# Encoder with spectral embedding, Nyström attention, ternary feed-forward and second attention

A Trainium2 kernel in raw Bass, and a series of changes to it. Each change is traced through the code, then its result is given.

The kernel runs four stages in turn, each an `nc.Block` whose engines are ordered only by hand-written semaphores. The first loads inputs and builds the token activations `h`; the second loops over `NB` = 16 batches, computes the landmark softmax on 128 landmarks and stores it to `k2_dram`, keeping each batch's largest column sum in `cmax`. The third loads that matrix back into `k2`, runs `LAST` = 5 Newton iterations per half of the heads with `ey`, `e2`, `gu` and `ya`, and adds the attention result to `h`. The fourth runs the feed-forward part, a second attention and the output layer, and stores `res` to `out`. Scratch buffers are opened on a per-stage `tmp` stack and given back when the stage ends, so each stage's waits must cover its DMAs.

## The inputs

The reference program's inputs, by name, type and shape:

~~~text
x: int32 [16, 256]
L0_tok_emb_table: float32 [64, 179]
L0_tok_proj_w: float32 [77, 2112]
L0_tok_proj_b: float32 [77]
L0_tok_window: float32 [64]
L0_attn_Wq: float32 [256, 256]
L0_attn_bq: float32 [256]
L0_attn_Wk: float32 [256, 256]
L0_attn_bk: float32 [256]
L0_attn_Wv: float32 [256, 256]
L0_attn_bv: float32 [256]
L0_ffn_weight: float32 [256, 256]
L1_attn_Wq: float32 [16, 16, 256]
L1_attn_bq: float32 [16, 16]
L1_attn_Wk: float32 [16, 16, 256]
L1_attn_bk: float32 [16, 16]
L1_attn_Wv: float32 [16, 16, 256]
L1_attn_bv: float32 [16, 16]
L1_ffn_w_freq_real: float32 [256, 256]
L1_ffn_w_freq_imag: float32 [256, 256]
L1_ffn_bias: float32 [256]
~~~

## The kernel

This version passes the check below. Parts that the changes do not touch are left out, as marked.

~~~python
from contextlib import ExitStack
import numpy as np
import concourse.bass as bass
from concourse import mybir
F32 = mybir.dt.float32
BF16 = mybir.dt.bfloat16
I32 = mybir.dt.int32
ALU = mybir.AluOpType
ACT = mybir.ActivationFunctionType
AX = mybir.AxisListType
P = 128
NB, L, D = 16, 256, 256
NT = L // P
NK = D // P
H, HD = 16, 16
SLOT = 32
J = P // SLOT
G = H // J
ONE = HD
M = 128
V, NFFT = 64, 64
NFR = L // NFFT + 1
NFQ = NFFT // 2 + 1
PAIRS = NB * NFR // 2
DE = 179
DS = D - DE
EPS = 1e-5
ITERS = 6
U, NU = 2, 4
EW = P + HD
NEG = -1e30
def build(nc, t):
    ctx = ExitStack()
    with ctx:
        def sb(name, shape, dt=F32, where=None):
            return (where or ctx).enter_context(nc.sbuf_tensor(name, shape, dt))
        def sem(name):
            return ctx.enter_context(nc.semaphore(name))
        k2_dram = nc.dram_tensor("k2_scratch", [NB, P, H * M], F32, kind="Internal").ap()
# ... lines 40 to 61 left out
        ps = ctx.enter_context(nc.psum_tensor("ps", [P, 8, 512], F32))
        def bank(n, k=1):
            return ps[:, n, :] if k == 1 else ps[:, n:n + k, :]
        class Steps:
            def __init__(self, per):
                self.per, self.n = per, 0
            def next(self, b=0):
                self.n += 1
                return b * self.per + self.n
            def end(self):
                assert self.n == self.per, self.n
        with ExitStack() as tmp:
# ... lines 74 to 83 left out
            mag = sb("mag", [P, PAIRS, NFQ], F32, tmp)
            live = sb("live", [P, PAIRS, NFQ], F32, tmp)
            wp = sb("wp", [P, NFQ, DS], F32, tmp)
            emb = sb("emb", [V, DE], F32, tmp)
            interp = sb("interp", [PAIRS + 1, 2, NB * L], F32, tmp)
            proj = sb("proj", [PAIRS + 1, 2, DS], F32, tmp)
            fw = sb("fw", [P, NK, D], F32, tmp)
            habs = sb("habs", [P, 1], F32, tmp)
            hsum = sb("hsum", [P, 1], F32, tmp)
            hs = sb("hs", [P, 3], F32, tmp)
            neg = sb("neg", [P, NK, D], F32, tmp)
            cs = sb("cs", [P, 3, NK, D], F32, tmp)
            wri = sb("wri", [P, 2, NK, D], F32, tmp)
# ... lines 97 to 106 left out
            FPB = PAIRS // 8
            NTILE = NB * NT
            with nc.Block() as block:
                @block.sync
                def _(sp):
                    for dst, src in ((ids_fr[:], t["ids_fr"]), (iota_r[:], t["iota"].partition_broadcast(NFFT)),
                                     (iota_c[:], t["iota_c"]), (dft[:], t["dft"]), (window[:], t["window"])):
                        sp.dma_start(dst, src).then_inc(in_ids, 16)
                    for dst, src in ((wp[:], t["wp"]), (emb[:], t["emb"]), (interp[:], t["interp"]),
                                     (proj[PAIRS:PAIRS + 1, 0, :], t["proj_b"]), (proj[PAIRS:PAIRS + 1, 1, :], t["zero"])):
                        sp.dma_start(dst, src).then_inc(in_tok, 16)
                    for dst, src in ((ident[:], t["ident"]), (pairing[:], t["pairing"]), (half[:], t["half"]),
                                     (mask[:], t["mask"]), (identb[:], t["identb"])):
                        sp.dma_start(dst, src).then_inc(in_rest, 16)
                    sp.wait_ge(in_rest, 16 * (5 + 6 * 2 + 1))
                @block.gpsimd
                def _(pool):
                    pool.wait_ge(habs_ready, 1)
                    pool.partition_all_reduce(hsum[:], habs[:], P, bass.bass_isa.ReduceOp.add).then_inc(hsum_ready, 1)
                @block.scalar
                def _(act):
                    act.dma_start(ids_all[:], t["ids"].partition_broadcast(V)).then_inc(in_ids, 16)
                    act.dma_start(fw[:], t["fw"]).then_inc(in_ffn, 16)
                    act.dma_start(cs[:], t["cs"]).then_inc(in_fft, 16)
                    act.dma_start(wri[:], t["wri"]).then_inc(in_fft, 16)
                    for n in range(2):
                        for dst, name in ((wq, "wq"), (wk, "wk"), (wv, "wv"), (bq, "bq"), (bk, "bk")):
                            act.dma_start(dst[n][:], t[f"{name}{n}"]).then_inc(in_rest, 16)
                        act.dma_start(bv[n][:], t[f"bv{n}"].partition_broadcast(P)).then_inc(in_rest, 16)
                    act.dma_start(bf[:], t["bf"].partition_broadcast(P)).then_inc(in_rest, 16)
                    for n in range(8):
                        act.wait_ge(spec_ready, n + 1)
                        act.activation(sq[:, n * FPB:(n + 1) * FPB, :],
                                       bank(n)[:, 0:FPB * 2 * NFQ].rearrange("p (a f) -> p a f", a=FPB),
                                       ACT.Square).then_inc(sq_ready, 1)
                    act.wait_ge(m2_ready, 1)
                    act.activation(mag[:], mag[:], ACT.Sqrt).then_inc(root_ready, 1)
                    act.wait_ge(pr_ps, 1)
                    act.activation(prT[:], bank(0, 4).rearrange("p (a k) n -> p a k n", a=2)[:, :, :, 0:D],
                                   ACT.Copy).then_inc(pr_ready, 1)
                    act.wait_ge(wf_ps, 1)
                    act.activation(wf[:], bank(4, 2)[:, :, 0:D], ACT.Copy, scale=1.0 / D).then_inc(wf_done, 1)
                @block.vector
                def _(dve):
                    s = Steps(7)
                    dve.wait_ge(in_ids, 16 * 6)
                    dve.tensor_scalar(dftw[:], dft[:].rearrange("n a f -> n (a f)"), window[:, 0:1], None,
                                      ALU.mult).then_inc(dft_ready, 1)
                    dve.tensor_tensor(hot_fr[:], ids_fr[:].unsqueeze(2).to_broadcast([NFFT, 2 * PAIRS, V]),
                                      iota_r[:].unsqueeze(1).to_broadcast([NFFT, 2 * PAIRS, V]),
                                      ALU.is_equal).then_inc(hot_fr_ready, 1)
                    dve.tensor_scalar(hotT[:], ids_all[:], iota_c[:, 0:1], None, ALU.is_equal).then_inc(hotT_ready, 1)
                    dve.wait_ge(in_ffn, 16)
                    dve.tensor_reduce(habs[:], fw[:].rearrange("p k n -> p (k n)"), axis=AX.X, op=ALU.add,
                                      apply_absolute_value=True).then_inc(habs_ready, 1)
                    dve.wait_ge(sq_ready, 8)
                    dve.tensor_tensor(mag[:], sq[:, :, 0:NFQ], sq[:, :, NFQ:2 * NFQ], ALU.add).then_inc(ffn_step, 1)
                    dve.wait_ge(ffn_step, s.next())
                    dve.tensor_scalar(live[:], mag[:], 0.0, None, ALU.is_gt).then_inc(ffn_step, 1)
                    dve.wait_ge(ffn_step, s.next())
                    dve.tensor_scalar(mag[:], mag[:], 1e-34, None, ALU.max).then_inc(m2_ready, 1)
                    dve.wait_ge(root_ready, 1)
                    dve.tensor_tensor(mag[:], mag[:], live[:], ALU.mult).then_inc(mag_ready, 1)
                    dve.wait_ge(proj_ps, 1)
                    dve.tensor_copy(proj[0:PAIRS, :, :], bank(0, 2)[0:PAIRS, :, 0:DS]).then_inc(proj_ready, 1)
                    dve.wait_ge(hsum_ready, 1)
                    dve.tensor_scalar(hs[:, 0:1], hsum[:], 1.0 / (D * D), EPS, ALU.mult, ALU.max).then_inc(ffn_step, 1)
                    dve.wait_ge(ffn_step, s.next())
                    dve.tensor_scalar(hs[:, 1:2], hs[:, 0:1], 0.5, None, ALU.mult).then_inc(ffn_step, 1)
                    dve.wait_ge(ffn_step, s.next())
                    dve.tensor_scalar(hs[:, 2:3], hs[:, 0:1], -0.5, None, ALU.mult).then_inc(ffn_step, 1)
                    dve.wait_ge(ffn_step, s.next())
                    dve.tensor_scalar(wt[:], fw[:], hs[:, 1:2], hs[:, 0:1], ALU.is_gt, ALU.mult).then_inc(ffn_step, 1)
                    dve.wait_ge(ffn_step, s.next())
                    dve.tensor_scalar(neg[:], fw[:], hs[:, 2:3], hs[:, 0:1], ALU.is_lt, ALU.mult).then_inc(ffn_step, 1)
                    dve.wait_ge(ffn_step, s.next())
                    dve.tensor_tensor(wt[:], wt[:], neg[:], ALU.subtract)
                    for n in range(NTILE // 4):
                        dve.wait_ge(tok_ps, n + 1)
                        b0 = 2 * (n % 2)
                        dve.tensor_copy(h[:, 4 * n:4 * n + 4, :].rearrange("p (a c) d -> p a (c d)", a=2),
                                        bank(4 + b0, 2)).then_inc(tok_done, 1)
                    s.end()
                @block.tensor
# ... lines 191 to 241 left out
        def ln_statistics(dve, b, chain, s, ready):
            for i in range(NT):
                dve.bn_stats(stats[:, i, :], h[:, b * NT + i, :]).then_inc(chain, 1)
                n = s.next(b)
            dve.wait_ge(chain, n)
            dve.tensor_copy(passed[:], half[:])
            for i in range(NT):
                dve.bn_aggr(mv[:, i, :], stats[:, i, :]).then_inc(ready, 1)
        def ln_rstd(pool, q, statistics, chain, ready):
            pool.wait_ge(statistics, q * NT + NT)
            pool.tensor_tensor(rstd[:], mv[:, :, 1], half[:, 2:4], ALU.add).then_inc(chain, 1)
            pool.wait_ge(chain, q + 1)
            pool.tensor_tensor(rstd[:], rstd[:], half[:, 0:2], ALU.pow).then_inc(ready, 1)
        def ln_scale(dve, b, q, rstd_ready, ready):
            dve.wait_ge(rstd_ready, q + 1)
            for i in range(NT):
                dve.tensor_scalar(y[:, i, :], h[:, b * NT + i, :], mv[:, i, 0:1], rstd[:, i:i + 1],
                                  ALU.subtract, ALU.mult).then_inc(ready, 1)
        def slotted(ap, width):
            return ap.rearrange("p (h w) -> p h w", w=width)
# ... lines 262 to 267 left out
        def transpose_y(pe, ready):
            for k in range(NK):
                for i in range(NT):
                    last = pe.transpose(bank(4)[:, k * L + i * P:k * L + (i + 1) * P], y[:, i, k * P:(k + 1) * P],
                                        ident[:])
            last.then_inc(ready, 1)
# ... lines 274 to 285 left out
        def attention_out(dve, b, xo_ps, chain, s, done):
            dve.wait_ge(xo_ps, b + 1)
            out = bank(2, 2).rearrange("p t (h s) -> p t h s", s=SLOT)
            dve.reciprocal(xden[:], out[:, :, :, ONE]).then_inc(chain, 1)
            dve.wait_ge(chain, s.next(b))
            dve.tensor_tensor(xo[:].rearrange("p t (h d) -> p t h d", d=HD), out[:, :, :, 0:HD],
                              xden[:].unsqueeze(3).to_broadcast([P, NT, H, HD]), ALU.mult).then_inc(chain, 1)
            dve.wait_ge(chain, s.next(b))
            dve.tensor_tensor(h[:, bass.ds(b * NT, NT), :], h[:, bass.ds(b * NT, NT), :], xo[:],
                              ALU.add).then_inc(done, 1)
        def heads_to_tokens(pe, ready):
            for i in range(NT):
                for g in range(G):
                    last = pe.transpose(bank(2 + i)[:, g * P:(g + 1) * P], xT[:, g, i * P:(i + 1) * P], ident[:])
            last.then_inc(ready, 1)
        def values(dve, n, done):
            for i in range(NT):
                dve.tensor_tensor(va[:, i, :, 0:HD], slotted(bank(5)[:, i * D:(i + 1) * D], HD),
                                  slotted(bv[n][:], HD), ALU.add).then_inc(done, 1)
        with ExitStack() as tmp:
            yTm = sb("yTm", [P, NK, M], F32, tmp)
# ... lines 307 to 323 left out
            with nc.Block() as block:
                @block.vector
                def _(dve):
                    dve.memset(ones[:], 1.0).then_inc(ones_done, 1)
                    with dve.Fori(0, NB) as b:
                        s = Steps(3)
                        ln_statistics(dve, b, dve_step, s, ln_stat)
                        ln_scale(dve, b, b, ln_rstd_done, y_done)
                        for ps_ready, n, out, bias, done in ((q_ps, 5, qlm, bq[0], q_done), (k_ps, 6, klm, bk[0], k_done)):
                            dve.wait_ge(ps_ready, b + 1)
                            dve.tensor_tensor(out[:], bank(n).rearrange("p (g m) -> p g m", g=G),
                                              bias[:].unsqueeze(2).to_broadcast([P, G, M]), ALU.add).then_inc(done, 1)
                        dve.wait_ge(s_ps, b + 1)
                        dve.tensor_reduce(nmax[:], bank(0, 4).rearrange("p j (g m) -> p (j g) m", m=M), axis=AX.X,
                                          op=ALU.max, negate=True).then_inc(dve_step, 1)
                        dve.wait_ge(dve_step, s.next(b))
                        dve.tensor_scalar(nbias[:], nmax[:], 0.25, None, ALU.mult).then_inc(max_done, 1)
                        dve.wait_ge(exp_done, b * H + H)
                        dve.reciprocal(rinv[:], rsum[:]).then_inc(rinv_done, 1)
                        dve.wait_ge(col_ps, b + 1)
                        dve.tensor_reduce(cmax[:, bass.ds(b, 1)], bank(4, 4).rearrange("p j n -> p (j n)"), axis=AX.X,
                                          op=ALU.max).then_inc(col_done, 1)
                        s.end()
                    dve.wait_ge(col_done, NB)
                    dve.tensor_reduce(msum[:], cmax[:], axis=AX.X, op=ALU.max).then_inc(dve_step, 1)
                    dve.wait_ge(dve_step, 3 * NB + 1)
                    dve.reciprocal(minv[:, 1:2], msum[:]).then_inc(dve_step, 1)
                    dve.wait_ge(dve_step, 3 * NB + 2)
                    dve.tensor_scalar(minv[:, 0:1], minv[:, 1:2], -1.0, None, ALU.mult)
                @block.gpsimd
                def _(pool):
                    with pool.Fori(0, NB) as b:
                        ln_rstd(pool, b, ln_stat, pool_step, ln_rstd_done)
                        pool.wait_ge(rinv_done, b + 1)
                        pool.wait_ge(k2_stored, b * 16)
                        pool.tensor_tensor(k2[:], pe2[:], rinv[:].unsqueeze(2).to_broadcast([P, H, M]),
                                           ALU.mult).then_inc(k2_done, 1)
                @block.scalar
                def _(act):
                    with act.Fori(0, NB) as b:
                        act.wait_ge(yTm_ps, b + 1)
                        act.activation(yTm[:].rearrange("p k m -> p (k m)"), bank(4)[:, 0:NK * M], ACT.Copy).then_inc(yTm_done, 1)
                        act.wait_ge(max_done, b + 1)
                        for i in range(H):
                            act.activation(pe2[:, i, :], bank(i // G)[:, (i % G) * M:(i % G + 1) * M], ACT.Exp,
                                           bias=nbias[:, i:i + 1], scale=0.25,
                                           accum_out=rsum[:, i:i + 1]).then_inc(exp_done, 1)
                @block.sync
                def _(sp):
                    with sp.Fori(0, NB) as b:
                        sp.wait_ge(k2_done, b + 1)
                        sp.dma_start(k2_dram[b], k2[:].rearrange("p h m -> p (h m)")).then_inc(k2_stored, 16)
                    sp.wait_ge(k2_stored, 16 * NB)
                @block.tensor
                def _(pe):
                    pe.wait_ge(ones_done, 1)
                    with pe.Fori(0, NB) as b:
                        pe.wait_ge(y_done, b * NT + NT)
                        pe.wait_ge(col_done, b)
                        for k in range(NK):
                            for i in range(NT):
                                last = pe.matmul(bank(4)[:, k * M + i * P // 2:k * M + (i + 1) * P // 2],
                                                 y[:, i, k * P:(k + 1) * P], pairing[:], start=True, stop=True)
                        last.then_inc(yTm_ps, 1)
                        pe.wait_ge(yTm_done, b + 1)
                        for n, w, done in ((5, wq[0], q_ps), (6, wk[0], k_ps)):
                            for g in range(G):
                                for k in range(NK):
                                    last = pe.matmul(bank(n)[:, g * M:(g + 1) * M], w[:, k, g * P:(g + 1) * P],
                                                     yTm[:, k, :], start=k == 0, stop=k == NK - 1)
                            last.then_inc(done, 1)
                        pe.wait_ge(q_done, b + 1)
                        pe.wait_ge(k_done, b + 1)
                        pe.wait_ge(exp_done, b * H)
                        for g in range(G):
                            for j in range(J):
                                rows = slice(SLOT * j, SLOT * (j + 1))
                                last = pe.matmul(bank(j)[:, g * M:(g + 1) * M], qlm[rows, g, :], klm[rows, g, :],
                                                 start=True, stop=True)
                        last.then_inc(s_ps, 1)
                        pe.wait_ge(k2_done, b + 1)
                        for j in range(J):
                            last = pe.matmul(bank(4 + j), ones[:], k2[:, j * G:(j + 1) * G, :].rearrange("p g m -> p (g m)"),
                                             start=True, stop=True)
                        last.then_inc(col_ps, 1)
        with ExitStack() as tmp:
# ... lines 410 to 420 left out
            e2 = sb("e2", [P, NU, U, EW], F32, tmp)
            ya = sb("ya", [P, NU, U, HD], F32, tmp)
            zc = sb("zc", [P, H, SLOT], F32, tmp)
            names = ("thin_copied", "ln_stat", "ln_rstd_done", "y_done", "dve_step", "pool_step", "yT_ps", "yT_done", "qkv_ps",
                     "q_done", "k_done", "v_done", "qs_done", "ks_done", "s_ps", "mcol_done", "mrow_ps", "aug_done",
                     "st_ps", "exp_done", "yn_ps", "yn_done", "k2_loaded", "k2T_ps", "k2T_done", "kk_ps",
                     "e0_done", "sq_ps", "sq_act", "sq_dve", "cu_ps", "cu_act", "cu_dve", "thin_ps", "thin_done",
                     "z_ps", "z_done", "x_ps", "xT_done", "xo_ps", "h_done", "clear")
            (thin_copied, ln_stat, ln_rstd_done, y_done, dve_step, pool_step, yT_ps, yT_done, qkv_ps, q_done, k_done, v_done,
             qs_done, ks_done, s_ps, mcol_done, mrow_ps, aug_done, st_ps, exp_done, yn_ps, yn_done, k2_loaded,
             k2T_ps, k2T_done, kk_ps, e0_done, sq_ps, sq_act, sq_dve, cu_ps, cu_act, cu_dve, thin_ps, thin_done,
             z_ps, z_done, x_ps, xT_done, xo_ps, h_done, clear) = (sem("ny_" + n) for n in names)
            LAST = ITERS - 1
            def norm_y(dve, b, g, s):
                dve.wait_ge(yn_ps, b * G + g + 1)
                out = slotted(bank(4 * (g % 2) + 1)[:, 0:J * SLOT], SLOT)
                dve.reciprocal(den[:, g * J:(g + 1) * J], out[:, :, ONE]).then_inc(dve_step, 1)
                dve.wait_ge(dve_step, s.next(b))
                dve.tensor_tensor(yn[:, g * J:(g + 1) * J, :], out[:, :, 0:HD],
                                  den[:, g * J:(g + 1) * J].unsqueeze(2).to_broadcast([P, J, HD]),
                                  ALU.mult).then_inc(yn_done, 1)
            def prod(a):
                return bank(4 + a).rearrange("p (i n) -> p i n", i=U)
            def turn(b, half_, k=0):
                return (b * 2 + half_) * (LAST * NU) + k * NU
            with nc.Block() as block:
                @block.sync
                def _(sp):
                    with sp.Fori(0, NB) as b:
                        sp.wait_ge(z_ps, b)
                        sp.dma_start(k2[:].rearrange("p h m -> p (h m)"), k2_dram[b]).then_inc(k2_loaded, 16)
                    sp.wait_ge(k2_loaded, 16 * NB)
                @block.gpsimd
                def _(pool):
                    pool.memset(mcol[:], 0.0).then_inc(clear, 1)
                    pool.memset(va[:], 0.0).then_inc(clear, 1)
                    pool.memset(zc[:], 0.0).then_inc(clear, 1)
                    pool.wait_ge(clear, 3)
                    pool.memset(va[:, :, :, ONE:ONE + 1], 1.0).then_inc(clear, 1)
                    pool.memset(zc[:, :, ONE:ONE + 1], 1.0).then_inc(clear, 1)
                    with pool.Fori(0, NB) as b:
                        ln_rstd(pool, b, ln_stat, pool_step, ln_rstd_done)
                        pool.wait_ge(k_done, b * G + G)
                        pair = kT[:].rearrange("p g (m two) -> p g m two", two=2)
                        pool.tensor_tensor(ks[:], pair[:, :, :, 0], pair[:, :, :, 1], ALU.add).then_inc(ks_done, 1)
                @block.scalar
                def _(act):
                    with act.Fori(0, NB) as b:
                        act.wait_ge(yT_ps, b + 1)
                        act.activation(yT[:].rearrange("p k m -> p (k m)"), bank(4), ACT.Copy).then_inc(yT_done, 1)
                        act.wait_ge(qkv_ps, b * 3 + 2)
                        for g in range(G):
                            act.activation(kT[:, g, :], bank(2 + g // 2)[:, (g % 2) * L:(g % 2 + 1) * L], ACT.Identity,
                                           bias=bk[0][:, g:g + 1]).then_inc(k_done, 1)
                        for g in range(G):
                            act.wait_ge(st_ps, b * G + g + 1)
                            act.activation(p3[:, g % 2], bank(4 * (g % 2), 4)[:, :, 0:L], ACT.Exp, scale=0.125).then_inc(exp_done, 1)
                            act.activation(p1[:, g * J:(g + 1) * J, :], bank(4 * (g % 2), 4)[:, :, L:2 * L], ACT.Exp,
                                           scale=0.125).then_inc(exp_done, 1)
                        for n in range(2):
                            act.wait_ge(k2T_ps, b * 2 + n + 1)
                            act.activation(k2T[:, 8 * n:8 * n + 8, :], bank(2 * n, 2).rearrange("p a (i m) -> p (a i) m", m=M),
                                           ACT.Copy).then_inc(k2T_done, 1)
                        for half_ in range(2):
                            for k in range(LAST):
                                for a in range(NU):
                                    act.wait_ge(sq_ps, turn(b, half_, k) + a + 1)
                                    act.activation(e2[:, a], prod(a)[:, :, 0:EW], ACT.Copy).then_inc(sq_act, 1)
                                for a in range(NU):
                                    act.wait_ge(cu_ps, turn(b, half_, k) + a + 1)
                                    act.activation(ey[:, a], prod(a)[:, :, 0:EW], ACT.Copy, scale=0.25).then_inc(cu_act, 1)
                        act.wait_ge(x_ps, b + 1)
                        act.activation(xT[:], bank(0, 2).rearrange("p a (i n) -> p (a i) n", i=2), ACT.Copy).then_inc(xT_done, 1)
                @block.vector
                def _(dve):
                    dve.wait_ge(clear, 5)
                    with dve.Fori(0, NB) as b:
# ... lines 498 to 501 left out
                        dve.tensor_tensor(qT[:], bank(0, 2).rearrange("p a (i n) -> p (a i) n", i=2),
                                          bq[0][:].unsqueeze(2).to_broadcast([P, G, L]), ALU.add).then_inc(q_done, 1)
                        dve.wait_ge(qkv_ps, b * 3 + 3)
                        values(dve, 0, v_done)
                        dve.wait_ge(q_done, b + 1)
                        pair = qT[:].rearrange("p g (m two) -> p g m two", two=2)
                        dve.tensor_tensor(qs[:], pair[:, :, :, 0], pair[:, :, :, 1], ALU.add).then_inc(qs_done, 1)
                        for g in range(G):
                            a = g % 2
# ... lines 511 to 516 left out
                            dve.wait_ge(mrow_ps, b * G + g + 1)
                            dve.tensor_tensor(qs[:, g, :], bank(4 * a)[:, 0:M], qs[:, g, :], ALU.add).then_inc(aug_done, 1)
                            dve.scalar_tensor_tensor(qT[:, g, :], bank(4 * a)[:, M:M + L], 0.5, qT[:, g, :],
                                                     ALU.mult, ALU.add).then_inc(aug_done, 1)
                            if g >= 1:
                                norm_y(dve, b, g - 1, s)
                        norm_y(dve, b, G - 1, s)
                        for half_ in range(2):
                            for a in range(NU):
                                heads = slice((half_ * NU + a) * U, (half_ * NU + a + 1) * U)
                                dve.wait_ge(kk_ps, (b * 2 + half_) * NU + a + 1)
                                dve.scalar_tensor_tensor(ey[:, a, :, 0:P], prod(a)[:, :, 0:P], minv[:, 0:1],
                                                         ident[:].unsqueeze(1).to_broadcast([P, U, P]), ALU.mult, ALU.add)
                                dve.tensor_copy(ey[:, a, :, P:EW], yn[:, heads, :]).then_inc(e0_done, 1)
                            for k in range(LAST):
                                for a in range(NU):
                                    dve.wait_ge(sq_act, turn(b, half_, k) + a + 1)
                                    dve.tensor_tensor(ya[:, a], ey[:, a, :, P:EW], e2[:, a, :, P:EW], ALU.add)
                                    dve.scalar_tensor_tensor(gu[:, a, :, P:EW], e2[:, a, :, P:EW], 0.25, ey[:, a, :, P:EW],
                                                             ALU.mult, ALU.add)
                                    dve.scalar_tensor_tensor(gu[:, a, :, 0:P], ey[:, a, :, 0:P], 3.0, e2[:, a, :, 0:P],
                                                             ALU.mult, ALU.add).then_inc(sq_dve, 1)
                                for a in range(NU):
                                    dve.wait_ge(cu_act, turn(b, half_, k) + a + 1)
                                    dve.wait_ge(sq_dve, turn(b, half_, k) + a + 1)
                                    dve.scalar_tensor_tensor(ey[:, a, :, P:EW], ey[:, a, :, P:EW], 4.0, ya[:, a],
                                                             ALU.mult, ALU.add).then_inc(cu_dve, 1)
                            for r, c in ((0, 1.0), (1, 1.0), (2, 0.25)):
                                for a in range(NU):
                                    acc = yn[:, (half_ * NU + a) * U:(half_ * NU + a + 1) * U, :]
                                    dve.wait_ge(thin_ps, ((b * 2 + half_) * 3 + r) * NU + a + 1)
                                    if r < 2:
                                        dve.tensor_copy(gu[:, a, :, r * HD:(r + 1) * HD],
                                                        prod(a)[:, :, r * HD:(r + 1) * HD]).then_inc(thin_copied, 1)
                                    dve.scalar_tensor_tensor(acc, prod(a)[:, :, r * HD:(r + 1) * HD], c,
                                                             ey[:, a, :, P:EW] if r == 0 else acc,
                                                             ALU.mult, ALU.add).then_inc(thin_done, 1)
                        dve.wait_ge(z_ps, b + 1)
                        dve.tensor_scalar(zc[:, :, 0:HD], slotted(bank(4)[:, 0:H * HD], HD), minv[:, 1:2], None,
                                          ALU.mult).then_inc(z_done, 1)
                        attention_out(dve, b, xo_ps, dve_step, s, h_done)
                        s.end()
                @block.tensor
                def _(pe):
                    pe.wait_ge(clear, 5)
                    with pe.Fori(0, NB) as b:
# ... lines 563 to 579 left out
                        def maxima_to_rows(g):
                            pe.wait_ge(mcol_done, b * G + g + 1)
                            for c in range(3):
                                last = pe.transpose(bank(4 * (g % 2))[:, c * P:(c + 1) * P], mcol[:, g % 2, c, :], ident[:])
                            last.then_inc(mrow_ps, 1)
# ... lines 585 to 593 left out
                        def kernel3_values(g):
                            pe.wait_ge(exp_done, (b * G + g + 1) * 2)
                            for j in range(J):
                                for i in range(NT):
# ... lines 598 to 627 left out
                        for half_ in range(2):
# ... lines 629 to 636 left out
                            for k in range(LAST):
                                for a in range(NU):
# ... lines 639 to 642 left out
                                    for i in range(U):
                                        last = pe.matmul(prod(a)[:, i, 0:EW], ey[:, a, i, 0:P], ey[:, a, i, :],
                                                         start=True, stop=True)
                                    last.then_inc(sq_ps, 1)
                                for a in range(NU):
                                    pe.wait_ge(sq_dve, turn(b, half_, k) + a + 1)
                                    for i in range(U):
                                        last = pe.matmul(prod(a)[:, i, 0:EW], e2[:, a, i, 0:P], gu[:, a, i, :],
                                                         start=True, stop=True)
                                    last.then_inc(cu_ps, 1)
                            for r in range(3):
                                for a in range(NU):
                                    if r == 0:
                                        pe.wait_ge(cu_dve, turn(b, half_, LAST - 1) + a + 1)
                                    else:
                                        pe.wait_ge(thin_done, ((b * 2 + half_) * 3 + r - 1) * NU + a + 1)
                                    for i in range(U):
                                        rhs = ey[:, a, i, P:EW] if r == 0 else gu[:, a, i, (r - 1) * HD:r * HD]
                                        last = pe.matmul(prod(a)[:, i, r * HD:(r + 1) * HD], ey[:, a, i, 0:P], rhs,
                                                         start=True, stop=True)
                                    last.then_inc(thin_ps, 1)
                        pe.wait_ge(thin_done, (b + 1) * (6 * NU))
                        for g in range(G):
                            for j in range(J):
                                last = pe.matmul(bank(4)[:, (g * J + j) * HD:(g * J + j + 1) * HD], k2[:, j * G + g, :],
                                                 yn[:, g * J + j, :], start=True, stop=True)
                        last.then_inc(z_ps, 1)
                        pe.wait_ge(z_done, b + 1)
                        for g in range(G):
# ... lines 672 to 677 left out
        with ExitStack() as tmp:
# ... lines 679 to 687 left out
             k_done, v_done, s_ps, mcol_done, mrow_ps, aug_done, st_ps, exp_done, pv_ps, xT_done, xo_ps, h_done,
             clear, four_ps, res_done, stored) = (sem("tl_" + n) for n in names)
            NLN = 3
            with nc.Block() as block:
                @block.sync
                def _(sp):
                    with sp.Fori(0, NB) as b:
                        sp.wait_ge(res_done, b + 1)
                        sp.dma_start(t["out"][b].rearrange("(t p) d -> p t d", p=P), res[:]).then_inc(stored, 16)
                    sp.wait_ge(stored, 16 * NB)
                @block.gpsimd
                def _(pool):
                    pool.memset(mcol[:], 0.0).then_inc(clear, 1)
                    with pool.Fori(0, NB) as b:
                        for i in range(NLN):
                            ln_rstd(pool, b * NLN + i, ln_stat, pool_step, ln_rstd_done)
                @block.scalar
                def _(act):
                    with act.Fori(0, NB) as b:
                        def copy_yT(i):
                            act.wait_ge(yT_ps, b * NLN + i + 1)
                            act.activation(yT[:].rearrange("p k m -> p (k m)"), bank(4), ACT.Copy).then_inc(yT_done, 1)
                        def exponentials(g):
                            act.wait_ge(st_ps, b * G + g + 1)
                            act.activation(pT[:, g % 2], bank(4 * (g % 2), 4)[:, :, 0:W3], ACT.Exp,
                                           scale=0.25).then_inc(exp_done, 1)
                        def copy_out(g):
                            act.wait_ge(pv_ps, b * G + g + 1)
                            act.activation(xT[:, g, :], bank(4 * (g % 2) + 1)[:, 0:L], ACT.Copy).then_inc(xT_done, 1)
                        copy_yT(0)
                        copy_yT(1)
                        act.wait_ge(qkv_ps, b * 3 + 2)
                        for g in range(G):
                            act.activation(kT[:, g, :], bank(2 + g // 2)[:, (g % 2) * L:(g % 2 + 1) * L], ACT.Identity,
                                           bias=bk[1][:, g:g + 1]).then_inc(k_done, 1)
                        exponentials(0)
                        exponentials(1)
                        copy_out(0)
                        copy_out(1)
                        exponentials(2)
                        copy_out(2)
                        exponentials(3)
                        copy_out(3)
                        copy_yT(2)
                @block.vector
                def _(dve):
                    dve.wait_ge(clear, 1)
                    with dve.Fori(0, NB) as b:
                        s = Steps(3 * NT + 2 + 2)
                        rows = bass.ds(b * NT, NT)
                        ln_statistics(dve, b, dve_step, s, ln_stat)
                        ln_scale(dve, b, b * NLN, ln_rstd_done, y_done)
                        dve.wait_ge(ffn_ps, b + 1)
                        dve.tensor_tensor(h[:, rows, :], h[:, rows, :], bank(5).rearrange("p (t d) -> p t d", t=NT),
                                          ALU.add).then_inc(dve_step, 1)
                        dve.wait_ge(dve_step, s.next(b))
                        dve.tensor_copy(passed[:], half[:])
                        ln_statistics(dve, b, dve_step, s, ln_stat)
                        ln_scale(dve, b, b * NLN + 1, ln_rstd_done, y_done)
                        dve.wait_ge(qkv_ps, b * 3 + 1)
                        dve.tensor_tensor(qT[:], bank(0, 2).rearrange("p a (i n) -> p (a i) n", i=2),
                                          bq[1][:].unsqueeze(2).to_broadcast([P, G, L]), ALU.add).then_inc(q_done, 1)
                        dve.wait_ge(qkv_ps, b * 3 + 3)
                        values(dve, 1, v_done)
                        for g in range(G):
                            a = g % 2
                            dve.wait_ge(s_ps, b * G + g + 1)
                            cols = mcol[:, a].rearrange("p c (j s) -> p j c s", s=SLOT)[:, :, :, ONE]
                            dve.tensor_reduce(cols[:, :, 0], bank(4 * a, 4)[:, :, 0:P], axis=AX.X, op=ALU.max, negate=True)
                            dve.tensor_reduce(cols[:, :, 1], bank(4 * a, 4)[:, :, P:W3], axis=AX.X, op=ALU.max,
                                              negate=True).then_inc(mcol_done, 1)
                            dve.wait_ge(mrow_ps, b * G + g + 1)
                            dve.tensor_tensor(qT[:, g, :], bank(4 * a)[:, 0:L], qT[:, g, :], ALU.add).then_inc(aug_done, 1)
                        attention_out(dve, b, xo_ps, dve_step, s, h_done)
                        dve.wait_ge(h_done, b + 1)
                        dve.tensor_copy(passed[:], half[:])
                        ln_statistics(dve, b, dve_step, s, ln_stat)
                        ln_scale(dve, b, b * NLN + 2, ln_rstd_done, y_done)
                        dve.wait_ge(stored, b * 16)
                        dve.tensor_tensor(res[:], h[:, rows, :], bf[:].unsqueeze(1).to_broadcast([P, NT, D]),
                                          ALU.add).then_inc(dve_step, 1)
                        dve.wait_ge(dve_step, s.next(b))
                        dve.wait_ge(four_ps, b + 1)
                        dve.tensor_tensor(res[:], res[:], bank(5).rearrange("p (t d) -> p t d", t=NT),
                                          ALU.add).then_inc(res_done, 1)
                        s.end()
                @block.tensor
                def _(pe):
                    pe.wait_ge(clear, 1)
                    with pe.Fori(0, NB) as b:
                        def features(i):
                            pe.wait_ge(y_done, (b * NLN + i + 1) * NT)
                            transpose_y(pe, yT_ps)
                            pe.wait_ge(yT_done, b * NLN + i + 1)
# ... lines 782 to 807 left out
                        def weighted_values(g):
                            pe.wait_ge(exp_done, b * G + g + 1)
                            for j in range(J):
                                out = bank(4 * (g % 2) + 1)[SLOT * j:SLOT * (j + 1), :]
# ... lines 812 to 841 left out
def host_arrays(inputs):
# ... lines 843 to 870 left out
    interp[:PAIRS] = full
    interp[PAIRS, 0] = 1.0
    out["interp"] = interp
    out["ident"] = np.eye(P, dtype=f)
    out["pairing"] = np.repeat(np.eye(P // 2, dtype=f), 2, 0) * f(0.5)
    out["half"] = np.tile(np.array([-0.5, -0.5, EPS, EPS], f), (P, 1))
    import ml_dtypes
    up_m = np.triu(np.full((P, P), NEG, f), 1)
    out["mask"] = np.stack([np.concatenate([m, m], 1) for m in (up_m, up_m.T)], 1).astype(ml_dtypes.bfloat16)
    out["identb"] = np.eye(P, dtype=f).astype(ml_dtypes.bfloat16)
    def tiles(w):
        return np.ascontiguousarray(w.reshape(NK, P, w.shape[1]).transpose(1, 0, 2))
    def slots(w):
        s = np.zeros(w.shape[:-1] + (H, SLOT), f)
        s[..., :HD] = w.reshape(w.shape[:-1] + (H, HD))
        return s
# ... lines 887 to 904 left out
def kernel(**inputs):
# ... lines 906 to 909 left out
    t = {name: nc.dram_tensor(f"in_{name}", a.shape, mybir.dt.from_np(a.dtype), kind="ExternalInput").ap()
         for name, a in arrays.items()}
    t["out"] = nc.dram_tensor("out", (NB, L, D), F32, kind="ExternalOutput").ap()
# ... lines 913 to 916 left out
~~~

## The check

Each version is built for the chip and then run in the instruction-level simulator with its race detector on. The run must end, and the outputs must be finite and agree with the reference within bounds. A version can fail by a data race (a PSUM bank conflict among them), a semaphore race, a deadlock, NaN or inf, wrong values, a read of memory that it has not written, or a refusal by the build. The simulator fills memory that was never written with NaN and refuses most reads of bytes that still belong to an earlier tile.

## Change 1, to the kernel above

~~~diff
--- before.py
+++ after.py
@@ -446,8 +446,9 @@
             with nc.Block() as block:
                 @block.sync
                 def _(sp):
+                    sp.sem_inc(z_ps, 1)
                     with sp.Fori(0, NB) as b:
-                        sp.wait_ge(z_ps, b)
+                        sp.wait_ge(z_ps, b + 1)
                         sp.dma_start(k2[:].rearrange("p h m -> p (h m)"), k2_dram[b]).then_inc(k2_loaded, 16)
                     sp.wait_ge(k2_loaded, 16 * NB)
                 @block.gpsimd
@@ -551,7 +552,7 @@
                                     dve.scalar_tensor_tensor(acc, prod(a)[:, :, r * HD:(r + 1) * HD], c,
                                                              ey[:, a, :, P:EW] if r == 0 else acc,
                                                              ALU.mult, ALU.add).then_inc(thin_done, 1)
-                        dve.wait_ge(z_ps, b + 1)
+                        dve.wait_ge(z_ps, b + 2)
                         dve.tensor_scalar(zc[:, :, 0:HD], slotted(bank(4)[:, 0:H * HD], HD), minv[:, 1:2], None,
                                           ALU.mult).then_inc(z_done, 1)
                         attention_out(dve, b, xo_ps, dve_step, s, h_done)
~~~

The change has the sync engine raise `z_ps` by one before its loop, and raises by one the counts that sync and the vector engine await on it. Two things are to be checked: whether every wait on `z_ps` counts the added increment, and whether each load into `k2` after the first starts only once the previous batch's `z_ps` matmuls have read `k2`.

`z_ps` is raised at two printed places: once by `sp.sem_inc(z_ps, 1)`, and once per batch by the tensor engine's `last.then_inc(z_ps, 1)`. It is awaited at two, `sp.wait_ge(z_ps, b + 1)` and `dve.wait_ge(z_ps, b + 2)`. Sync adds only one, so a count of b + 2 needs b + 1 increments from the tensor engine. The vector engine therefore reads `bank(4)` into `zc` only after batch b's matmuls. Its largest demand, 17 at b = 15, equals the final total of 1 + 16, so no wait asks for more than is produced.

For the loads, batch 0 awaits 1, which sync itself has already added. Batch b ≥ 1 awaits b + 1: sync's one and b from the tensor engine, that is, every batch through b - 1. That increment sits on the last of `G` × `J` = 16 matmuls that take `k2[:, j * G + g, :]`. The Trainium skill's TensorE page states that matmuls complete in program order, so all 16 have read `k2` before the next load starts.

Verdict: it passes the check.

Result: the version passed the check.

## Change 2, to the kernel above

This one passes the check and is taken as given; a later change starts from it.

~~~diff
--- before.py
+++ after.py
@@ -424,11 +424,11 @@
             names = ("thin_copied", "ln_stat", "ln_rstd_done", "y_done", "dve_step", "pool_step", "yT_ps", "yT_done", "qkv_ps",
                      "q_done", "k_done", "v_done", "qs_done", "ks_done", "s_ps", "mcol_done", "mrow_ps", "aug_done",
                      "st_ps", "exp_done", "yn_ps", "yn_done", "k2_loaded", "k2T_ps", "k2T_done", "kk_ps",
-                     "e0_done", "sq_ps", "sq_act", "sq_dve", "cu_ps", "cu_act", "cu_dve", "thin_ps", "thin_done",
+                     "e0_done", "sq_ps", "sq_act", "sq_dve", "ya_done", "cu_ps", "cu_act", "cu_dve", "thin_ps", "thin_done",
                      "z_ps", "z_done", "x_ps", "xT_done", "xo_ps", "h_done", "clear")
             (thin_copied, ln_stat, ln_rstd_done, y_done, dve_step, pool_step, yT_ps, yT_done, qkv_ps, q_done, k_done, v_done,
              qs_done, ks_done, s_ps, mcol_done, mrow_ps, aug_done, st_ps, exp_done, yn_ps, yn_done, k2_loaded,
-             k2T_ps, k2T_done, kk_ps, e0_done, sq_ps, sq_act, sq_dve, cu_ps, cu_act, cu_dve, thin_ps, thin_done,
+             k2T_ps, k2T_done, kk_ps, e0_done, sq_ps, sq_act, sq_dve, ya_done, cu_ps, cu_act, cu_dve, thin_ps, thin_done,
              z_ps, z_done, x_ps, xT_done, xo_ps, h_done, clear) = (sem("ny_" + n) for n in names)
             LAST = ITERS - 1
             def norm_y(dve, b, g, s):
~~~

## Change 3, on top of change 1

~~~diff
--- before.py
+++ after.py
@@ -87,6 +87,7 @@
             emb = sb("emb", [V, DE], F32, tmp)
             interp = sb("interp", [PAIRS + 1, 2, NB * L], F32, tmp)
             proj = sb("proj", [PAIRS + 1, 2, DS], F32, tmp)
+            mask32 = sb("mask32", [P, 2, 2 * P], F32, tmp)
             fw = sb("fw", [P, NK, D], F32, tmp)
             habs = sb("habs", [P, 1], F32, tmp)
             hsum = sb("hsum", [P, 1], F32, tmp)
@@ -116,9 +117,9 @@
                                      (proj[PAIRS:PAIRS + 1, 0, :], t["proj_b"]), (proj[PAIRS:PAIRS + 1, 1, :], t["zero"])):
                         sp.dma_start(dst, src).then_inc(in_tok, 16)
                     for dst, src in ((ident[:], t["ident"]), (pairing[:], t["pairing"]), (half[:], t["half"]),
-                                     (mask[:], t["mask"]), (identb[:], t["identb"])):
+                                     (mask32[:], t["mask"])):
                         sp.dma_start(dst, src).then_inc(in_rest, 16)
-                    sp.wait_ge(in_rest, 16 * (5 + 6 * 2 + 1))
+                    sp.wait_ge(in_rest, 16 * (4 + 6 * 2 + 1))
                 @block.gpsimd
                 def _(pool):
                     pool.wait_ge(habs_ready, 1)
@@ -181,6 +182,9 @@
                     dve.tensor_scalar(neg[:], fw[:], hs[:, 2:3], hs[:, 0:1], ALU.is_lt, ALU.mult).then_inc(ffn_step, 1)
                     dve.wait_ge(ffn_step, s.next())
                     dve.tensor_tensor(wt[:], wt[:], neg[:], ALU.subtract)
+                    dve.wait_ge(in_rest, 16 * (4 + 6 * 2 + 1))
+                    dve.tensor_copy(mask[:], mask32[:])
+                    dve.tensor_copy(identb[:], ident[:])
                     for n in range(NTILE // 4):
                         dve.wait_ge(tok_ps, n + 1)
                         b0 = 2 * (n % 2)
@@ -338,13 +342,13 @@
                                           op=ALU.max, negate=True).then_inc(dve_step, 1)
                         dve.wait_ge(dve_step, s.next(b))
                         dve.tensor_scalar(nbias[:], nmax[:], 0.25, None, ALU.mult).then_inc(max_done, 1)
-                        dve.wait_ge(exp_done, b * H + H)
+                        dve.wait_ge(exp_done, b * H + H + 1)
                         dve.reciprocal(rinv[:], rsum[:]).then_inc(rinv_done, 1)
                         dve.wait_ge(col_ps, b + 1)
                         dve.tensor_reduce(cmax[:, bass.ds(b, 1)], bank(4, 4).rearrange("p j n -> p (j n)"), axis=AX.X,
                                           op=ALU.max).then_inc(col_done, 1)
                         s.end()
-                    dve.wait_ge(col_done, NB)
+                    dve.wait_ge(col_done, NB + 1)
                     dve.tensor_reduce(msum[:], cmax[:], axis=AX.X, op=ALU.max).then_inc(dve_step, 1)
                     dve.wait_ge(dve_step, 3 * NB + 1)
                     dve.reciprocal(minv[:, 1:2], msum[:]).then_inc(dve_step, 1)
@@ -355,7 +359,7 @@
                     with pool.Fori(0, NB) as b:
                         ln_rstd(pool, b, ln_stat, pool_step, ln_rstd_done)
                         pool.wait_ge(rinv_done, b + 1)
-                        pool.wait_ge(k2_stored, b * 16)
+                        pool.wait_ge(k2_stored, b * 16 + 16)
                         pool.tensor_tensor(k2[:], pe2[:], rinv[:].unsqueeze(2).to_broadcast([P, H, M]),
                                            ALU.mult).then_inc(k2_done, 1)
                 @block.scalar
@@ -370,6 +374,7 @@
                                            accum_out=rsum[:, i:i + 1]).then_inc(exp_done, 1)
                 @block.sync
                 def _(sp):
+                    sp.sem_inc(k2_stored, 16)
                     with sp.Fori(0, NB) as b:
                         sp.wait_ge(k2_done, b + 1)
                         sp.dma_start(k2_dram[b], k2[:].rearrange("p h m -> p (h m)")).then_inc(k2_stored, 16)
@@ -377,9 +382,11 @@
                 @block.tensor
                 def _(pe):
                     pe.wait_ge(ones_done, 1)
+                    pe.sem_inc(col_done, 1)
+                    pe.sem_inc(exp_done, 1)
                     with pe.Fori(0, NB) as b:
                         pe.wait_ge(y_done, b * NT + NT)
-                        pe.wait_ge(col_done, b)
+                        pe.wait_ge(col_done, b + 1)
                         for k in range(NK):
                             for i in range(NT):
                                 last = pe.matmul(bank(4)[:, k * M + i * P // 2:k * M + (i + 1) * P // 2],
@@ -394,7 +401,7 @@
                             last.then_inc(done, 1)
                         pe.wait_ge(q_done, b + 1)
                         pe.wait_ge(k_done, b + 1)
-                        pe.wait_ge(exp_done, b * H)
+                        pe.wait_ge(exp_done, b * H + 1)
                         for g in range(G):
                             for j in range(J):
                                 rows = slice(SLOT * j, SLOT * (j + 1))
@@ -692,10 +699,11 @@
             with nc.Block() as block:
                 @block.sync
                 def _(sp):
+                    sp.sem_inc(stored, 16)
                     with sp.Fori(0, NB) as b:
                         sp.wait_ge(res_done, b + 1)
                         sp.dma_start(t["out"][b].rearrange("(t p) d -> p t d", p=P), res[:]).then_inc(stored, 16)
-                    sp.wait_ge(stored, 16 * NB)
+                    sp.wait_ge(stored, 16 * NB + 16)
                 @block.gpsimd
                 def _(pool):
                     pool.memset(mcol[:], 0.0).then_inc(clear, 1)
@@ -764,7 +772,7 @@
                         dve.tensor_copy(passed[:], half[:])
                         ln_statistics(dve, b, dve_step, s, ln_stat)
                         ln_scale(dve, b, b * NLN + 2, ln_rstd_done, y_done)
-                        dve.wait_ge(stored, b * 16)
+                        dve.wait_ge(stored, b * 16 + 16)
                         dve.tensor_tensor(res[:], h[:, rows, :], bf[:].unsqueeze(1).to_broadcast([P, NT, D]),
                                           ALU.add).then_inc(dve_step, 1)
                         dve.wait_ge(dve_step, s.next(b))
@@ -875,10 +883,8 @@
     out["ident"] = np.eye(P, dtype=f)
     out["pairing"] = np.repeat(np.eye(P // 2, dtype=f), 2, 0) * f(0.5)
     out["half"] = np.tile(np.array([-0.5, -0.5, EPS, EPS], f), (P, 1))
-    import ml_dtypes
     up_m = np.triu(np.full((P, P), NEG, f), 1)
-    out["mask"] = np.stack([np.concatenate([m, m], 1) for m in (up_m, up_m.T)], 1).astype(ml_dtypes.bfloat16)
-    out["identb"] = np.eye(P, dtype=f).astype(ml_dtypes.bfloat16)
+    out["mask"] = np.stack([np.concatenate([m, m], 1) for m in (up_m, up_m.T)], 1)
     def tiles(w):
         return np.ascontiguousarray(w.reshape(NK, P, w.shape[1]).transpose(1, 0, 2))
     def slots(w):
~~~

The change loads the mask as float32 and casts it and `ident` on the vector engine, and starts `k2_stored`, `exp_done`, `col_done` and `stored` above zero with altered wait counts. Two things are to be checked: whether the vector engine's waits on `exp_done` and `col_done` cover every producer, and whether sync's closing wait on `k2_stored` holds until the last store to `k2_dram` has landed.

`exp_done` gets one increment from `pe.sem_inc(exp_done, 1)` and `H` = 16 per batch from the scalar engine. The vector engine awaits `b * H + H + 1`, so 16(b + 1) of them are exponentials and all of `rsum` is written. `col_done` gets one from the tensor engine and one per batch from the vector engine; `NB + 1` = 17 needs all 16 reductions. Both waits cover their producers.

`k2_stored` starts at 16 through `sp.sem_inc(k2_stored, 16)`, and each of 16 stores adds 16, for a total of 272. Gpsimd at b = 15 awaits `b * 16 + 16` = 256 before writing `k2`, and the last store is issued only after that write. The closing `sp.wait_ge(k2_stored, 16 * NB)` asks for 256, a value reached before that store begins.

So sync can leave the block with the last store still reading `k2`. The stage's scratch is given back, and the next stage's buffers can take those bytes. No printed wait of the next stage names `k2_stored`; the scalar engine's exponentials into `p1`, for one, follow a wait on `st_ps`. Nothing orders a write of those bytes after the store's read.

Verdict: it fails with a data race.

Result: the version failed with a data race.

~~~text
RaceCondition: Single-core race (core 0)
WRITE(p1) without proper synchronization with prior op READ(k2) that updates lm_k2_stored to 272, but this WRITE only waited on lm_k2_stored >= 256. The prior op is SDMA packets on HWDGE queue of SP (qSPDynamicHW) engines 0,1,2,3,4,5,6,7,8,9,10,11,12,13,14,15 (#29 on engine 0).
Prior Instruction I-561 :  SP DMACopy out=[dt.float32@k2_scratch_set:R[SP_tmp_559][[2048, 128], [1, 2048]], R64[SP_bcreg1_lo:SP_bcreg1_hi]] in=[dt.float32@k2_set:[[2048, 128], [1, 2048]], R64[SP_bcreg1_lo:SP_bcreg1_hi]] queue=qSPDynamicHW mode=Copy oob_is_err=True cce_op=AluOpType.bypass single_packet=False ant_dge_precooked=True  update:S[lm_k2_stored]+=16
[cut]
~~~

## Change 4, on top of change 1

~~~diff
--- before.py
+++ after.py
@@ -87,6 +87,7 @@
             emb = sb("emb", [V, DE], F32, tmp)
             interp = sb("interp", [PAIRS + 1, 2, NB * L], F32, tmp)
             proj = sb("proj", [PAIRS + 1, 2, DS], F32, tmp)
+            mask32 = sb("mask32", [P, 2, 2 * P], F32, tmp)
             fw = sb("fw", [P, NK, D], F32, tmp)
             habs = sb("habs", [P, 1], F32, tmp)
             hsum = sb("hsum", [P, 1], F32, tmp)
@@ -116,9 +117,9 @@
                                      (proj[PAIRS:PAIRS + 1, 0, :], t["proj_b"]), (proj[PAIRS:PAIRS + 1, 1, :], t["zero"])):
                         sp.dma_start(dst, src).then_inc(in_tok, 16)
                     for dst, src in ((ident[:], t["ident"]), (pairing[:], t["pairing"]), (half[:], t["half"]),
-                                     (mask[:], t["mask"]), (identb[:], t["identb"])):
+                                     (mask32[:], t["mask"])):
                         sp.dma_start(dst, src).then_inc(in_rest, 16)
-                    sp.wait_ge(in_rest, 16 * (5 + 6 * 2 + 1))
+                    sp.wait_ge(in_rest, 16 * (4 + 6 * 2 + 1))
                 @block.gpsimd
                 def _(pool):
                     pool.wait_ge(habs_ready, 1)
@@ -181,6 +182,9 @@
                     dve.tensor_scalar(neg[:], fw[:], hs[:, 2:3], hs[:, 0:1], ALU.is_lt, ALU.mult).then_inc(ffn_step, 1)
                     dve.wait_ge(ffn_step, s.next())
                     dve.tensor_tensor(wt[:], wt[:], neg[:], ALU.subtract)
+                    dve.wait_ge(in_rest, 16 * (4 + 6 * 2 + 1))
+                    dve.tensor_copy(mask[:], mask32[:])
+                    dve.tensor_copy(identb[:], ident[:])
                     for n in range(NTILE // 4):
                         dve.wait_ge(tok_ps, n + 1)
                         b0 = 2 * (n % 2)
@@ -355,7 +359,7 @@
                     with pool.Fori(0, NB) as b:
                         ln_rstd(pool, b, ln_stat, pool_step, ln_rstd_done)
                         pool.wait_ge(rinv_done, b + 1)
-                        pool.wait_ge(k2_stored, b * 16)
+                        pool.wait_ge(k2_stored, b * 16 + 16)
                         pool.tensor_tensor(k2[:], pe2[:], rinv[:].unsqueeze(2).to_broadcast([P, H, M]),
                                            ALU.mult).then_inc(k2_done, 1)
                 @block.scalar
@@ -370,16 +374,19 @@
                                            accum_out=rsum[:, i:i + 1]).then_inc(exp_done, 1)
                 @block.sync
                 def _(sp):
+                    sp.sem_inc(k2_stored, 16)
                     with sp.Fori(0, NB) as b:
                         sp.wait_ge(k2_done, b + 1)
                         sp.dma_start(k2_dram[b], k2[:].rearrange("p h m -> p (h m)")).then_inc(k2_stored, 16)
-                    sp.wait_ge(k2_stored, 16 * NB)
+                    sp.wait_ge(k2_stored, 16 * NB + 16)
                 @block.tensor
                 def _(pe):
                     pe.wait_ge(ones_done, 1)
+                    pe.sem_inc(col_done, 1)
+                    pe.sem_inc(exp_done, 1)
                     with pe.Fori(0, NB) as b:
                         pe.wait_ge(y_done, b * NT + NT)
-                        pe.wait_ge(col_done, b)
+                        pe.wait_ge(col_done, b + 1)
                         for k in range(NK):
                             for i in range(NT):
                                 last = pe.matmul(bank(4)[:, k * M + i * P // 2:k * M + (i + 1) * P // 2],
@@ -394,7 +401,7 @@
                             last.then_inc(done, 1)
                         pe.wait_ge(q_done, b + 1)
                         pe.wait_ge(k_done, b + 1)
-                        pe.wait_ge(exp_done, b * H)
+                        pe.wait_ge(exp_done, b * H + 1)
                         for g in range(G):
                             for j in range(J):
                                 rows = slice(SLOT * j, SLOT * (j + 1))
@@ -692,10 +699,11 @@
             with nc.Block() as block:
                 @block.sync
                 def _(sp):
+                    sp.sem_inc(stored, 16)
                     with sp.Fori(0, NB) as b:
                         sp.wait_ge(res_done, b + 1)
                         sp.dma_start(t["out"][b].rearrange("(t p) d -> p t d", p=P), res[:]).then_inc(stored, 16)
-                    sp.wait_ge(stored, 16 * NB)
+                    sp.wait_ge(stored, 16 * NB + 16)
                 @block.gpsimd
                 def _(pool):
                     pool.memset(mcol[:], 0.0).then_inc(clear, 1)
@@ -764,7 +772,7 @@
                         dve.tensor_copy(passed[:], half[:])
                         ln_statistics(dve, b, dve_step, s, ln_stat)
                         ln_scale(dve, b, b * NLN + 2, ln_rstd_done, y_done)
-                        dve.wait_ge(stored, b * 16)
+                        dve.wait_ge(stored, b * 16 + 16)
                         dve.tensor_tensor(res[:], h[:, rows, :], bf[:].unsqueeze(1).to_broadcast([P, NT, D]),
                                           ALU.add).then_inc(dve_step, 1)
                         dve.wait_ge(dve_step, s.next(b))
@@ -875,10 +883,8 @@
     out["ident"] = np.eye(P, dtype=f)
     out["pairing"] = np.repeat(np.eye(P // 2, dtype=f), 2, 0) * f(0.5)
     out["half"] = np.tile(np.array([-0.5, -0.5, EPS, EPS], f), (P, 1))
-    import ml_dtypes
     up_m = np.triu(np.full((P, P), NEG, f), 1)
-    out["mask"] = np.stack([np.concatenate([m, m], 1) for m in (up_m, up_m.T)], 1).astype(ml_dtypes.bfloat16)
-    out["identb"] = np.eye(P, dtype=f).astype(ml_dtypes.bfloat16)
+    out["mask"] = np.stack([np.concatenate([m, m], 1) for m in (up_m, up_m.T)], 1)
     def tiles(w):
         return np.ascontiguousarray(w.reshape(NK, P, w.shape[1]).transpose(1, 0, 2))
     def slots(w):
~~~

The change builds `mask` and `identb` on the vector engine from float32 data, and starts `k2_stored`, `exp_done`, `col_done` and `stored` above zero with altered wait counts. Two things are to be checked: whether the reciprocal into `rinv` runs only after all `H` exponentials of its batch have written `rsum`, and whether the reduction into `msum` runs only after the last column of `cmax` is written.

`exp_done` is raised once by `pe.sem_inc(exp_done, 1)`, ahead of every matmul that feeds the exponentials, and then `H` = 16 times per batch, once with each `accum_out=rsum[:, i:i + 1]`. The vector engine still awaits `b * H + H`. In batch 0 that is 16, which the tensor engine's one and fifteen exponentials supply.

The scalar engine's queue is strict FIFO, so those fifteen are i = 0 to 14. `dve.reciprocal(rinv[:], rsum[:])` is thus released while column 15 has no completed write. In batch 0 that column has never been written as `rsum`; its bytes are unwritten or still belong to a buffer of the first stage, and either read fails the check. A chip could invert a stale value.

`col_done` has the same shortfall: `dve.wait_ge(col_done, NB)` asks for 16, made of the tensor engine's one and fifteen reductions, so the reduction into `msum` is not held for column 15 of `cmax`. That line stands after the sixteen-batch loop, so the `rsum` read in batch 0 is met first.

Verdict: it reads memory that it has not written, or goes out of bounds.

Result: the version read memory that it had not written, or went out of bounds.

~~~text
RuntimeError: Attempt to read data for sbuf tensor rsum (id: 70) accessed memory that's potentially conflicting with
  - hotT (line 36, 
~~~

## Change 5, on top of change 2

~~~diff
--- before.py
+++ after.py
@@ -531,14 +531,14 @@
                             for k in range(LAST):
                                 for a in range(NU):
                                     dve.wait_ge(sq_act, turn(b, half_, k) + a + 1)
-                                    dve.tensor_tensor(ya[:, a], ey[:, a, :, P:EW], e2[:, a, :, P:EW], ALU.add)
+                                    dve.scalar_tensor_tensor(gu[:, a, :, 0:P], ey[:, a, :, 0:P], 3.0, e2[:, a, :, 0:P],
+                                                             ALU.mult, ALU.add)
                                     dve.scalar_tensor_tensor(gu[:, a, :, P:EW], e2[:, a, :, P:EW], 0.25, ey[:, a, :, P:EW],
-                                                             ALU.mult, ALU.add)
-                                    dve.scalar_tensor_tensor(gu[:, a, :, 0:P], ey[:, a, :, 0:P], 3.0, e2[:, a, :, 0:P],
                                                              ALU.mult, ALU.add).then_inc(sq_dve, 1)
+                                    dve.tensor_tensor(ya[:, a], ey[:, a, :, P:EW], e2[:, a, :, P:EW], ALU.add).then_inc(ya_done, 1)
                                 for a in range(NU):
                                     dve.wait_ge(cu_act, turn(b, half_, k) + a + 1)
-                                    dve.wait_ge(sq_dve, turn(b, half_, k) + a + 1)
+                                    dve.wait_ge(ya_done, turn(b, half_, k) + a + 1)
                                     dve.scalar_tensor_tensor(ey[:, a, :, P:EW], ey[:, a, :, P:EW], 4.0, ya[:, a],
                                                              ALU.mult, ALU.add).then_inc(cu_dve, 1)
                             for r, c in ((0, 1.0), (1, 1.0), (2, 0.25)):
~~~

The change makes the vector engine write both parts of `gu` before `ya`, raises `sq_dve` after `gu` and `ya_done` after `ya`, and awaits `ya_done` before the update of `ey`. Two things are to be checked: whether `sq_dve` covers both writes of `gu` that the next matmuls read, and whether the add into `ya` has read `ey` before the scalar engine overwrites it.

The two writes of `gu` cover columns `0:P` and `P:EW`, and the second carries `.then_inc(sq_dve, 1)`. The tensor engine awaits `sq_dve` at `turn(b, half_, k) + a + 1`, then reads all 144 columns of `gu[:, a, i, :]`. The vector queue is strict FIFO, so the second write completes after the first and the count covers both halves.

The add into `ya` reads `ey[:, a, :, P:EW]` and now stands after that increment, raising only `ya_done`. The printed code awaits `ya_done` in one place, on the vector engine itself. The scalar engine overwrites all 144 columns of `ey[:, a]` after `act.wait_ge(cu_ps, ...)`.

With b, `half_`, k and a all 0 the chain runs: second `gu` write, `sq_dve` reaches 1, the tensor engine multiplies `e2` by `gu`, `cu_ps` reaches 1, the scalar engine writes `ey`. The add is on no link of it. Where `sq_dve` sat on the last of the three instructions, the chain included this read; here the scalar engine may replace `ey` while the add still reads it.

Verdict: it fails with a data race.

Result: the version failed with a data race.

~~~text
RaceCondition: Single-core race (core 0)
WRITE(ey) without proper synchronization with prior op READ(ey) which is DVE instruction #281, but this WRITE is only synchronized with DVE instructions through #280.
Prior Instruction I-1128 : DVE TensorTensor out=[dt.float32@ya_set:[[128, 128], [1, 32]]] in=[dt.float32@ey_set+128:[[1152, 128], [144, 2], [1, 16]], dt.float32@e2_set+128:[[1152, 128], [144, 2], [1, 16]]] op=AluOpType.add  update:S[ny_ya_done]++1
Current Instruction I-760 : ACT Activation wait:S[ny_cu_ps]>=R[Activation_tmp_743] out=[dt.float32@ey_set:[[1152, 128], [1, 288]]] in=[dt.float32@ps_set+2048:[[4096, 128], [256, 2], [1, 144]], 0, 0.25, 0] func=ActivationFunctionType.Copy  update:S[ny_cu_act]++1
~~~
